# A change to a kernel

A Trainium2 kernel in raw Bass. Each change is traced through the code before it is run; then its result is given, and at the end why.

## The inputs

The reference program's inputs, by name, type and shape:

~~~text
x: float32 [3125, 128]
src: int32 [100000]
dst: int32 [100000]
L0_gnn_kernel: float32 [128, 128]
L0_gnn_kernel_attention: float32 [256, 1]
L1_gnn_Wm1: float32 [256, 256]
L1_gnn_bm1: float32 [256]
L1_gnn_Wm2: float32 [256, 256]
L1_gnn_bm2: float32 [256]
L1_gnn_Wm3: float32 [256, 128]
L1_gnn_bm3: float32 [128]
L1_gnn_Wn1: float32 [256, 256]
L1_gnn_bn1: float32 [256]
L1_gnn_Wn2: float32 [256, 128]
L1_gnn_bn2: float32 [128]
~~~

## The kernel

This version passes the check below. Parts that the changes do not touch are left out, as marked.

~~~python
import concourse.bass as bass
from concourse import mybir
from contextlib import ExitStack
P = 128
N = 3125
D = 128
H = 256
E = 100000
NBLK, BLK = 25, 125
TILES = 784
QROWS, QTILES = 112, 7
REAL_ROWS = E // (QTILES * P)
REST = E - REAL_ROWS * QTILES * P
PAD_DST = N
WIN = 25
SBLK, SW = 5, 625
WM = WIN * SBLK
NWIN = N // WIN
# ... lines 19 to 25 left out
PR = 4
BPT = 4
TURNS_A = (NBLK - 1) // BPT
BANK_BLKS = 3
CH = -(-NBLK // BANK_BLKS)
# ... lines 31 to 41 left out
GROUPS = TILES // GT
GW = 42
# ... lines 44 to 46 left out
NPAD = N + 1 + GW
STEPS = (N + GW) // GW + 1
EPS_ALPHA = 1e-07
EPS_LN = 1e-05
# ... lines 51 to 62 left out
class Counted:
    def __init__(self, ctx, nc, name):
        self.sem = ctx.enter_context(nc.semaphore(name))
        self.n = 0
    def inc(self, instruction, by=1):
# ... lines 68 to 74 stand in the diff
        EL = QTILES * P
        e_src = sb("e_src", [QROWS, EL], i32)
# ... lines 77 to 98 left out
        w_sb = sb("w_sb", [D, D], fp32)
        wT = sb("wT", [D, D], fp32)
        att_sb = sb("att_sb", [D, 2], fp32)
        wk = sb("wk", [D, D + 2], fp32)
        a1b = sb("a1b", [D, P], fp32)
# ... lines 104 to 109 stand in the diff
        keys_read = ctx.enter_context(nc.semaphore("keys_read"))
        loaded = ctx.enter_context(nc.semaphore("loaded"))
        k_turned = ctx.enter_context(nc.semaphore("k_turned"))
        k_copied = ctx.enter_context(nc.semaphore("k_copied"))
        ka_done = ctx.enter_context(nc.semaphore("ka_done"))
        wk_ready = ctx.enter_context(nc.semaphore("wk_ready"))
        x_turned = ctx.enter_context(nc.semaphore("x_turned"))
        x_copied = ctx.enter_context(nc.semaphore("x_copied"))
        h_done = ctx.enter_context(nc.semaphore("h_done"))
# ... lines 119 to 121 left out
        iota_done = ctx.enter_context(nc.semaphore("iota_done"))
# ... lines 123 to 128 left out
        range_back = ctx.enter_context(nc.semaphore("range_back"))
        dst16_ready = ctx.enter_context(nc.semaphore("dst16_ready"))
        dst16_out = ctx.enter_context(nc.semaphore("dst16_out"))
        windows_ready = ctx.enter_context(nc.semaphore("windows_ready"))
        groups_ready = ctx.enter_context(nc.semaphore("groups_ready"))
        tables_out = ctx.enter_context(nc.semaphore("tables_out"))
        tables_back = ctx.enter_context(nc.semaphore("tables_back"))
        passes_done = ctx.enter_context(nc.semaphore("passes_done"))
# ... lines 137 to 142 stand in the diff
            pool.memset(e_src[:, :], 0).then_inc(padded, 1)
            pool.memset(e_dst[:, :], PAD_DST).then_inc(padded, 1)
            pool.memset(onesf[:, :], 1.0).then_inc(iota_done, 1)
            pool.wait_ge(iota_done, 1)
            pool.affine_select(out=T.ident[:, :], in_=onesf[:, :], compare_op=ALU.is_equal, fill=0.0, base=0,
                               pattern=[[-1, P]], channel_multiplier=1).then_inc(iota_done, 1)
            for out, pattern, base, mult in ((up1[:, :], [[1, TILES]], 1, 0), (down[:, :], [[-1, TILES]], TILES, 0),
                                             (edge[:, :], [[WIN, 2]], 0, WIN),
                                             (steps[:, :], [[GW, STEPS]], 0, 0),
                                             (T.iota_n[:, :], [[1, SW + 1]], 0, 0),
                                             (T.iota_m[:, :, :, :], [[WM, WPB], [1, WM + 1], [0, TPT]], 0, 0),
                                             (T.iota_h[:, :, :, :], [[WM, WPB], [1, WM + 1], [0, HEAD]], 0, 0)):
                pool.iota(out, pattern, base=base, channel_multiplier=mult,
                          allow_small_or_imprecise_dtypes=True).then_inc(iota_done, 1)
            pool.memset(ones_n[:, :], 1.0).then_inc(eye_ready, 1)
            pool.wait_ge(eye_ready, 1)
# ... lines 159 to 164 stand in the diff
            for tile, lst in ((e_src, src), (e_dst, dst)):
                sp.dma_start(tile[0:REAL_ROWS, :], lst[0:REAL_ROWS * EL].rearrange("(q n) -> q n", n=EL)).then_inc(edges_in, 16)
                sp.dma_start(tile[REAL_ROWS:REAL_ROWS + 1, 0:REST], lst[REAL_ROWS * EL:E].rearrange("(q n) -> q n", q=1)).then_inc(edges_in, 16)
            sp.dma_start(w_sb[:, :], w0).then_inc(loaded, 16)
            sp.dma_start(att_sb[:, :], att.rearrange("(c f) o -> f (c o)", c=2), allow_slow_non_contiguous=True).then_inc(loaded, 16)
            sp.dma_start(T.x1[:, :, :], x.rearrange("(b n) f -> n b f", b=NBLK)).then_inc(loaded, 16)
# ... lines 171 to 180 left out
            with nc.allow_non_contiguous_dma(reason="a few hundred words"):
                sp.dma_start(scr_win.rearrange("(q c) -> q c", c=1), wtabi[0:NWIN, :], allow_slow_non_contiguous=True).then_inc(tables_out, 16)
            sp.wait_ge(groups_ready, 1)
            sp.dma_start(scr_pass[0, :].rearrange("(q r) -> q r", r=2), gpass[:, :]).then_inc(tables_out, 16)
            sp.dma_start(scr_pass[1, :].rearrange("(q r) -> q r", r=2), gbt[:, 0, :]).then_inc(tables_out, 16)
            sp.wait_ge(tables_out, 48)
            sp.dma_start(T.win_tab[0:1, 0:NWIN], scr_win.rearrange("(o n) -> o n", o=1)).then_inc(tables_back, 16)
            sp.dma_start(prow[0:1, :], scr_pass[0:1, :]).then_inc(tables_back, 16)
            sp.dma_start(T.base_row[0:1, :], scr_pass[1:2, :]).then_inc(tables_back, 16)
# ... lines 190 to 197 stand in the diff
                dve.wait_ge(step_done.sem, step_done.inc(ins))
            dve.wait_ge(edges_in, 64)
            dve.tensor_copy(keys[:, 3, :], e_dst[:, :]).then_inc(keys_ready, 1)
            step(dve.tensor_copy(keys[:, 2, :], e_src[:, :]))
            step(dve.tensor_scalar(e_blk[:, :], keys[:, 2, :], 1678.0, None, ALU.mult))
            step(dve.tensor_single_scalar(e_blk[:, :], e_blk[:, :], 20, ALU.logical_shift_right))
            step(dve.tensor_copy(blkf[:, :], e_blk[:, :]))
            dve.scalar_tensor_tensor(keys[:, 1, :], blkf[:, :], -float(SW), keys[:, 2, :], ALU.mult, ALU.add).then_inc(keys_ready, 1)
# ... lines 206 to 260 left out
        def _(pe):
# ... lines 262 to 291 left out
        def _(act):
            for b in range(NBLK):
                act.wait_ge(x_turned, b + 1)
                act.activation(xT[:, b * BLK:(b + 1) * BLK], psT[1 + b % 3][:, 0:BLK], ACT.Copy).then_inc(x_copied, 1)
            for b in range(NBLK):
                act.wait_ge(h_done, b + 1)
                act.activation(T.hx[:, b + 1, :], psT[b % 4][0:BLK, 0:D + 2], ACT.Copy).then_inc(h_copied, 1)
            for c in range(7):
                n0, n1 = c * 512, min(N, (c + 1) * 512)
                act.wait_ge(s1_done, c + 1)
                act.activation(T.s1r[:, n0:n1], psT[c % 4][:, 0:n1 - n0], ACT.Copy).then_inc(s1_copied, 1)
# ... lines 303 to 321 stand in the diff
        def sem(name):
            return ctx.enter_context(nc.semaphore(name))
        W2 = D + 1
        SWE, WME = SW + 1, WM + 1
        HALF = SWE // 2
        xn = T.x1
        hx, s1r = T.hx, T.s1r
        cnt = sb("cnt", [P, 2, N], fp32)
        pr = sb("pr", [BLK, PR, N], fp32)
# ... lines 331 to 337 left out
        row_at = sb("row_at", [P, 2, GATHERED], i32)
        caps = sb("caps", [BLK, 2], fp32)
# ... lines 340 to 345 stand in the diff
        head_free = sem("head_free")
        row_ready = sem("row_ready")
        apart_ready = sem("apart_ready")
        third_ready = sem("third_ready")
        gathered = [[sem(f"row_in{i}_{k}") for k in range(GATHERED)] for i in range(2)]
# ... lines 351 to 354 left out
        bank_read = sem("bank_read")
# ... lines 356 to 360 left out
        leaky_ready = sem("leaky_ready")
        exp_ready = sem("exp_ready")
# ... lines 363 to 375 stand in the diff
            return range(start, start + BANKS_AT[in_pair]) if v >= 0 else ()
        def blocks(eng, body):
            body(0, -1)
            with eng.Fori(0, TURNS_A, 1) as t:
                t = bounded(t, 0, TURNS_A - 1)
# ... lines 381 to 414 left out
        def _(sp):
            for s in range(2):
                sp.sem_inc(stage_out[s], 16)
            def body(t, v):
                for u in range(WPB):
                    w = (v + 1) * WPB + u
                    if u == 0:
                        sp.wait_ge(prob_ready, (t * BPT + v + 2) * 2)
                        sp.sem_inc(sp_order, 1)
                    sp.wait_ge(bank_read, t * (BPT * WPB) + w + 3)
# ... lines 425 to 435 stand in the diff
            def body(t, v):
                load(t, v, 0, WPB)
                for u in range(WPB):
                    w = (v + 1) * WPB + u
                    first, _ = tiles(u)
                    pool.wait_ge(head_free, t * (BPT * WPB) + w + 1)
                    pool.tensor_copy(row_at[:, w % 2, :], T.n_idx[:, bass.ds(first, GATHERED)]).then_inc(row_ready, 1)
                    pool.wait_ge(row_ready, t * (BPT * WPB) + w + 1)
                    pool.sem_inc(pool_order, 1)
                    for s in range(GATHERED):
# ... lines 446 to 451 stand in the diff
            pe.sem_inc(window_summed, 2)
            pe.sem_inc(ring_free, RING)
            pe.sem_inc(chunk_done, CH)
            def sum_chunk(t, v, c):
                n = (v // 2) * CH + c
                if c in (0, CUT_CH):
                    pe.wait_ge(prob_ready, (t * BPT + 2 * (v // 2)) * 2 + (5 if c == 0 else 6))
                pe.wait_ge(chunk_added, t * (2 * CH) + n + 1)
                first = (v // 2) * 2
                for a, b in enumerate(chunk(c)):
                    for k in range(2):
                        last = pe.matmul(psO[n % 2][0:BLK, a * W2:(a + 1) * W2], pr[:, (first + k) % PR, b * BLK:(b + 1) * BLK],
                                         hx[:, bass.ds(t * BPT + first + k, 1), 0:W2].rearrange("p o w -> p (o w)"), start=(k == 0), stop=(k == 1))
                last.then_inc(chunk_done, 1)
# ... lines 466 to 478 left out
            def tile(n, now, slot, t, v, u):
                bank = psC[((v + 1) * WPB + u) % 2]
                for s in range(TPT):
                    pe.wait_ge(ring_ready[s], now)
                    for k in range(2):
                        last = pe.matmul(bank[0:WME, k, 0:HALF], ring_m[:, bass.ds(slot, 1), :, s].rearrange("p o m -> p (o m)"),
                                         ring_n[:, bass.ds(slot, 1), s, k * HALF:(k + 1) * HALF].rearrange("p o n -> p (o n)"),
                                         start=False, stop=True, skip_group_check=True)
                last.then_inc(ring_free, 1)
            def after(t, v, u):
                w = (v + 1) * WPB + u
                pe.wait_ge(third_ready, t * (BPT * WPB) + w + 2)
                for k in range(2):
                    last = pe.matmul(psC[w % 2][0:WME, k, 0:HALF], head_m[:, w % 2, :, GATHERED], head_n[:, w % 2, GATHERED, k * HALF:(k + 1) * HALF],
# ... lines 493 to 500 stand in the diff
            regs = [act.alloc_register(f"act_win{i}") for i in range(WPB)]
            def apart_of(u, made):
                third = act.snap(act.snap(regs[u % WPB], min_val=0, max_val=PACK * TILES) >> 10, min_val=0, max_val=TILES - 1) + GATHERED
                act.wait_ge(third_ready, made + 1)
                act.activation(apart[:, :], T.iota_n[:, :], ACT.Square, bias=T.edge_keys[:, 1, bass.ds(third, 1)], scale=-1.0).then_inc(apart_ready, 1)
            def third_hot(w, made):
                act.wait_ge(apart_ready, made + 1)
                act.activation(head_n[:, w % 2, GATHERED, :], apart[:, :], ACT.Relu, bias=1.0, scale=-1.0).then_inc(third_ready, 1)
# ... lines 509 to 512 left out
            def body(t, v):
# ... lines 514 to 523 left out
                for u in range(WPB):
# ... lines 525 to 528 left out
                    act.activation(stage[0:WME, w % 2, :].rearrange("p (k n) -> p k n", k=2), psC[w % 2][0:WME, :, 0:HALF], ACT.Copy,
                                   accum_out=T.edges_of[0:WME, bass.ds(t * (BPT * WPB) + w, 1)]).then_inc(bank_read, 1)
                    third_hot(w + 1, made + u)
                    if u == CAP_AT:
                        act.wait_ge(leaky_ready, (t * BPT + v + 2) * 2)
                        act.activation(slot, slot, ACT.Relu, bias=caps[:, 0:1], scale=-1.0).then_inc(capped_ready, 1)
                    if u == EXP_AT:
# ... lines 536 to 543 stand in the diff
                dve.wait_ge(chain.sem, chain.inc(ins))
            dve.memset(caps[:, 0:1], 2.0 * CLIP).then_inc(caps_ready, 1)
            dve.memset(caps[:, 1:2], CLIP).then_inc(caps_ready, 1)
            dve.sem_inc(chunk_added, 2)
            dve.tensor_copy(block_keys[:, 0, :], T.row_keys[:, :, :].rearrange("p c n -> p (c n)")).then_inc(keys_shifted, 1)
            def add_chunk(t, v, c):
                n = (v // 2) * CH + c
                blks = chunk(c)
# ... lines 552 to 587 left out
            def after(t, v, u):
# ... lines 589 to 592 left out
                if u == SHIFT_AT:
                    shift_keys(v)
# ... lines 595 to 603 stand in the diff
                den = T.den[:, blks[0]:blks[-1] + 1]
                step(dve.tensor_scalar(den, acc[:, blks[0]:blks[-1] + 1, D], EPS_ALPHA, None, ALU.add))
                step(dve.reciprocal(den, den))
                for b in blks:
                    last = dve.scalar_tensor_tensor(xn[:, b, :], acc[:, b, 0:D], T.den[:, b:b + 1], xn[:, b, :], ALU.mult, ALU.add)
                step(last)
# ... lines 610 to 777 stand in the diff
        def sb(name, shape, dt):
            return ctx.enter_context(nc.sbuf_tensor(name, shape, dt))
        def sem(name):
            return ctx.enter_context(nc.semaphore(name))
        self.T, self.out = T, out
        self.cuts = [(a * BLK, min(NBLK, a + self.CB) * BLK) for a in range(0, NBLK, self.CB)]
# ... lines 784 to 799 left out
        self.var_ready = sem("var_ready")
        self.std_ready = sem("std_ready")
        self.rows_ready = sem("rows_ready")
        self.out_done = sem("out_done")
        self.chain = Counted(ctx, nc, "chain_u")
    def sync(self, sp):
        T = self.T
        rows = self.out.rearrange("(b n) f -> n b f", b=NBLK)
# ... lines 808 to 811 left out
    def tensor(self, pe):
        T, cuts, psM, psU, psV, msg, u1 = self.T, self.cuts, self.psM, self.psU, self.psV, self.msg, self.u1
# ... lines 814 to 842 left out
    def scalar(self, act):
        T, cuts = self.T, self.cuts
# ... lines 845 to 858 left out
    def vector(self, dve):
        T, cuts, psM, psV = self.T, self.cuts, self.psM, self.psV
        CUTS = len(cuts)
        def step(ins):
            dve.wait_ge(self.chain.sem, self.chain.inc(ins))
        for c in range(CUTS + 4):
            if c < CUTS:
# ... lines 866 to 872 left out
                bs = slice(a // BLK, z // BLK)
# ... lines 874 to 884 left out
            if c >= 4:
                a, z = cuts[c - 4]
                bs = slice(a // BLK, z // BLK)
# ... lines 888 to 892 left out
            if 3 <= c <= CUTS + 2:
                a, z = cuts[c - 3]
                bs = slice(a // BLK, z // BLK)
# ... lines 896 to 907 left out
def messages(nc, T, wm2, bm2, table_a, table_b, scr_dst, bm3, wm3, bn1, wn1, wn2, bn2, out):
    with ExitStack() as ctx:
        def sb(name, shape, dt):
            return ctx.enter_context(nc.sbuf_tensor(name, shape, dt))
        def sem(name):
            return ctx.enter_context(nc.semaphore(name))
# ... lines 914 to 937 left out
        loaded = sem("loaded_m")
# ... lines 939 to 953 left out
        rest_ready = sem("rest_ready_m")
        part2_ready = sem("part2_ready")
        part3_ready = sem("part3_ready")
        bias_ready = sem("bias_ready")
# ... lines 958 to 963 stand in the diff
        block = ctx.enter_context(nc.Block())
# ... lines 965 to 978 left out
        def _(sp):
# ... lines 980 to 990 left out
            def body(n, i, first, last):
                sp.reg_load(regs, T.base_i[0:1, bass.ds(i, GUN)])
                for u in range(GUN):
                    base = sp.snap(regs[u], min_val=0, max_val=N + 1)
# ... lines 995 to 1004 left out
        def _(pool):
            pool.iota(third_i[:, :], [[0, 1]], base=0, channel_multiplier=1).then_inc(setup_done, 1)
            def body(n, i, first, last):
                for u in range(GUN):
                    for k in range(GT):
                        if k % FETCH == 0:
                            pool.wait_ge(idx_ready, (n + u) * (GT // FETCH) + k // FETCH + 1)
                            pool.sem_inc(pool_order, 1)
                        pool.indirect_dma_start(ga[:, u, k, :], None, table_a,
                                                bass.IndirectOffsetOnAxis(ap=idx[:, u, k:k + 1], axis=0)).then_inc(gathered[u][k], 16)
            def end(p):
                pool.wait_ge(tables_next, p + 1)
                pool.sem_inc(pool_order, 1)
            sweeps(pool, None, body, end)
        @block.tensor
        def _(pe):
# ... lines 1021 to 1083 left out
        def _(act):
# ... lines 1085 to 1096 left out
            def part2(n, u, q):
                act.wait_ge(rest_ready, (n + u) * 2 + q + 3)
                act.activation(h2[1][:, u % 2, 2 * q:2 * q + 2, :], rest1[:, u % 2, 2 * q:2 * q + 2, :], ACT.Copy).then_inc(part2_ready, 1)
            def start(n):
                for u in range(GUN):
# ... lines 1102 to 1107 stand in the diff
                    part1(n, u, 0)
                    if not last:
# ... lines 1110 to 1122 left out
        def _(dve):
            def step(ins):
                dve.wait_ge(chain.sem, chain.inc(ins))
# ... lines 1126 to 1164 left out
            def rest(n, u, q):
# ... lines 1166 to 1203 left out
            def end(p):
                dve.wait_ge(agg_added, (p + 1) * GROUPS + 2)
                dve.tensor_scalar(T.edge_keys[:, 3, 0:TILES], T.edge_keys[:, 3, 0:TILES], -float(GW), None, ALU.add).then_inc(sweep_done, 1)
                dve.tensor_scalar(T.neg_base[:, :], T.neg_base[:, :], -float(GW), None, ALU.add).then_inc(sweep_done, 1)
                dve.tensor_scalar(T.base_row[:, :], T.base_row[:, :], float(GW), float(N + 1), ALU.add, ALU.min).then_inc(sweep_done, 1)
                dve.wait_ge(sweep_done, p * 4 + 3)
# ... lines 1210 to 1215 stand in the diff
class Tables:
    pass
def gnn_kernel(nc, x, src, dst, w0, att, wm1, bm1, wm2, bm2, wm3, bm3, wn1, bn1, wn2, bn2, out):
    def dram(name, shape, dt):
        return nc.dram_tensor(name, shape, dt, kind="Internal").ap()
    scr_tile = dram("scr_tile", (2, TILES), fp32)
    scr_dst = dram("scr_dst", (TILES * P,), i16)
    scr_win = dram("scr_win", (NWIN,), i32)
    scr_pass = dram("scr_pass", (2, GROUPS), fp32)
    scr_eye = dram("scr_eye", (SW, SW + 1), bf16)
    table_a = dram("table_a", (N, H), fp32)
    table_b = dram("table_b", (NPAD, 3 * H), bf16)
    with ExitStack() as ctx:
        def sb(name, shape, dt):
            return ctx.enter_context(nc.sbuf_tensor(name, shape, dt))
        T = Tables()
        T.edge_keys = sb("edge_keys", [P, 4, KEYS], fp32)
        T.src_idx = sb("src_idx", [P, TILES], i32)
        T.iota_n = sb("iota_n", [P, SW + 1], i16)
        T.win_tab = sb("win_tab", [1, NWIN + WPB], i32)
        T.base_row = sb("base_row", [1, GROUPS], fp32)
        T.base_i = sb("base_i", [1, GROUPS], i32)
        T.base_all = sb("base_all", [P, GROUPS], fp32)
        T.neg_base = sb("neg_base", [P, GROUPS], fp32)
        T.passes_f = sb("passes_f", [1, 1], fp32)
        T.passes_i = sb("passes_i", [1, 1], i32)
        T.edges_of = sb("edges_of", [P, NWIN], fp32)
        T.ident = sb("ident", [P, P], fp32)
        T.x1 = sb("x1", [BLK, NBLK, D], fp32)
        T.den = sb("den", [BLK, NBLK], fp32)
# ... lines 1246 to 1251 stand in the diff
            T.iota_m = sb_early("iota_m", [P, WPB, WM + 1, TPT], i16)
# ... lines 1253 to 1265 stand in the diff
        T.wa = sb("wa_u", [P, 2, H], fp32)
# ... lines 1267 to 1274 stand in the diff
def kernel(**inputs):
    import numpy as np
# ... lines 1277 to 1288 left out
~~~

## The check

Each version is built for the chip and then run in the instruction-level simulator with its race detector on. The run must end, and the outputs must be finite and agree with the reference within bounds. A version can fail by a data race, a semaphore race, a deadlock, NaN or inf, wrong values, a read of memory that it has not written, or a refusal by the build. The simulator fills memory that was never written with NaN and refuses most reads of bytes that still belong to an earlier tile. The race detector takes semaphore waits and drains, with what follows from them, as order. Queue order serves between TensorE's matmuls and transposes, except in the row-tile case below; on another engine it does not order a compute instruction's write after an earlier compute instruction's read, whatever the distance. It also counts as data races, when nothing orders them, two engines on one PSUM bank and 32-partition quadrant, reads included; two matmuls from different row tiles of one tiling mode into one bank and quadrant; and two Pool instructions in which different Q7 cores both read or both write the same 16 partitions, the cores being counted from each operand's start partition. A wait on an engine's compute instruction covers its earlier compute instructions. Most reads of SBUF or PSUM bytes last written under another tensor's name are refused, padding included.

## Change 1, to the kernel above

~~~diff
--- before.py
+++ after.py
@@ -68,7 +68,7 @@
         instruction.then_inc(self.sem, by)
         self.n += by
         return self.n
-def index_tables(nc, src, dst, x, w0, att, T, scr_tile, scr_dst, scr_win, scr_pass, scr_eye):
+def index_tables(nc, src, dst, x, w0, att, T, scr_tile, scr_dst, scr_win, scr_pass, scr_eye, table_b):
     with ExitStack() as ctx:
         def sb(name, shape, dt):
             return ctx.enter_context(nc.sbuf_tensor(name, shape, dt))
@@ -104,6 +104,7 @@
         xT = sb("xT", [D, N], fp32)
         ones_n = sb("ones_n", [BLK, SW + 1], bf16)
         eye = sb("eye", [BLK, SBLK, SW + 1], bf16)
+        zpad = sb("zpad", [NPAD - N, 3 * H], bf16)
         KB = 3
         psK = [ctx.enter_context(nc.psum_tensor(f"psK{i}", [P, 512], fp32)) for i in range(KB)]
         psT = [ctx.enter_context(nc.psum_tensor(f"psT{i}", [P, 512], fp32)) for i in range(4)]
@@ -137,6 +138,8 @@
         step_done = Counted(ctx, nc, "step_done")
         eye_ready = ctx.enter_context(nc.semaphore("eye_ready"))
         eye_out = ctx.enter_context(nc.semaphore("eye_out"))
+        zpad_ready = ctx.enter_context(nc.semaphore("zpad_ready"))
+        zpad_out = ctx.enter_context(nc.semaphore("zpad_out"))
         block = ctx.enter_context(nc.Block())
         @block.gpsimd
         def _(pool):
@@ -159,6 +162,7 @@
             for k in range(SBLK):
                 pool.affine_select(out=eye[:, k, :], in_=ones_n[:, :], compare_op=ALU.is_equal, fill=0.0, base=k * BLK,
                                    pattern=[[-1, SW + 1]], channel_multiplier=1).then_inc(eye_ready, 1)
+            pool.memset(zpad[:, :], 0.0).then_inc(zpad_ready, 1)
         @block.sync
         def _(sp):
             sp.wait_ge(padded, 2)
@@ -190,8 +194,11 @@
             sp.dma_start(T.base_all[:, :], scr_pass[1:2, :].broadcast_to([P, GROUPS])).then_inc(tables_back, 16)
             sp.wait_ge(eye_ready, 1 + SBLK)
             sp.dma_start(scr_eye.rearrange("(k p) n -> p k n", p=BLK), eye[:, :, :]).then_inc(eye_out, 16)
+            sp.wait_ge(zpad_ready, 1)
+            sp.dma_start(table_b[N:NPAD, :], zpad[:, :]).then_inc(zpad_out, 16)
             sp.wait_ge(eye_out, 16)
             sp.wait_ge(dst16_out, 16)
+            sp.wait_ge(zpad_out, 16)
         @block.vector
         def _(dve):
             def step(ins):
@@ -303,19 +310,7 @@
             act.activation(T.s2_low[:, :], T.hx[:, 1:NBLK + 1, D + 1], ACT.Copy, bias=CLIP, scale=SLOPE)
             act.activation(T.s2_up[:, :], T.hx[:, 1:NBLK + 1, D + 1], ACT.Copy, bias=CLIP)
             act.activation(T.hx[:, :, D:D + 1], onesf[0:BLK, 0:NBLK + 1].rearrange("p (b o) -> p b o", o=1), ACT.Copy)
-def layernorm(dve, step, T, rows, moments_ready, std_ready, cuts, cut_ready):
-    for b in range(NBLK):
-        last = dve.bn_aggr(T.mv[:, b, :], T.stats[:, b, :])
-    step(last)
-    step(dve.tensor_scalar(T.den[:, :], T.mv[:, :, 1], EPS_LN, None, ALU.add))
-    dve.sem_inc(moments_ready, 1)
-    dve.wait_ge(std_ready, 1)
-    step(dve.reciprocal(T.den[:, :], T.std[:, :]))
-    for a, z in cuts:
-        for b in range(a // BLK, z // BLK):
-            last = dve.tensor_scalar(rows[:, b, :], rows[:, b, :], T.mv[:, b, 0:1], T.den[:, b:b + 1], ALU.subtract, ALU.mult)
-        last.then_inc(cut_ready, 1)
-def attention(nc, T, scr_eye):
+def attention(nc, T, scr_eye, wm1, bm1, table_a, table_b):
     with ExitStack() as ctx:
         def sb(name, shape, dt):
             return ctx.enter_context(nc.sbuf_tensor(name, shape, dt))
@@ -340,6 +335,22 @@
         stage = sb("stage", [P, 2, SWE], fp32)
         psC = [ctx.enter_context(nc.psum_tensor(f"psC{i}", [P, 2, 512], fp32)) for i in range(2)]
         psO = [ctx.enter_context(nc.psum_tensor(f"psO{i}", [P, 512], fp32)) for i in range(2)]
+        psX = ctx.enter_context(nc.psum_tensor("psX", [P, 512], fp32))
+        psD = ctx.enter_context(nc.psum_tensor("psD", [P, 512], fp32))
+        NB = 3
+        PAIRS = -(-NBLK // 2)
+        DM = 4
+        DCUTS = -(-WIN // DM)
+        ones = sb("ones_t", [WIN, P], fp32)
+        mask = sb("mask", [P, WIN], fp32)
+        node_has = sb("node_has", [WIN, NWIN], fp32)
+        node_inv = sb("node_inv", [WIN, NWIN], fp32)
+        spread = pr[0:WIN, 2, :].rearrange("p (m w) -> p m w", m=WIN)
+        a_st = pr[:, 3, 0:NB * 2 * H].rearrange("p (s b h) -> p s b h", s=NB, b=2)
+        rest = pr[:, 3, NB * 2 * H:2 * NB * 2 * H].rearrange("p (s b h) -> p s b h", s=NB, b=2)
+        b_st = cnt[0:BLK, 1, 0:NB * 3 * H].bitcast(bf16).rearrange("p (s b c h) -> p s b c h", s=NB, b=2, c=3)
+        w = cnt[:, 1, NB * 3 * H:NB * 3 * H + 2 * H]
+        b1 = cnt[:, 1, NB * 3 * H + 2 * H:NB * 3 * H + 3 * H]
         cleared = sem("cleared")
         caps_ready = sem("caps_ready")
         head_ready = sem("head_ready")
@@ -363,13 +374,33 @@
         prob_ready = sem("prob_ready")
         chunk_done = sem("chunk_done")
         chunk_added = sem("chunk_added")
-        moments_ready = sem("moments_ready")
-        std_ready = sem("std_ready")
+        loaded = sem("loaded_t")
+        mask_ready = sem("mask_ready")
+        nodes_summed = sem("nodes_summed")
+        spread_ready = sem("spread_ready")
+        edges_summed = sem("edges_summed")
+        edges_read = sem("edges_read")
+        var_ready = sem("var_ready_a")
+        std_ready = sem("std_ready_a")
         rows_ready = sem("rows_ready_a")
+        x_turned = sem("x_turned_t")
+        x_copied = sem("x_copied_t")
+        ab_done = sem("ab_done")
+        a_ready = sem("a_ready")
+        part_ready = [sem(f"part_ready{i}") for i in range(3)]
+        rest_ready = [sem(f"rest_ready{i}") for i in range(2)]
+        a_out = [sem(f"a_out{i}") for i in range(NB)]
+        b_out = [sem(f"b_out{i}") for i in range(NB)]
         chain = Counted(ctx, nc, "chain_a")
         block = ctx.enter_context(nc.Block())
         def chunk(c):
             return list(range(c * BANK_BLKS, min(NBLK, (c + 1) * BANK_BLKS)))
+        def pair(g):
+            return list(range(2 * g, min(NBLK, 2 * g + 2)))
+        def pairs_of(c):
+            return [g for g in range(PAIRS) if 0 <= c < CH and pair(g)[-1] // BANK_BLKS == c]
+        def some_nodes(c):
+            return c * DM, min(WIN, (c + 1) * DM)
         def chunks_at(v, u):
             in_pair = (v % 2) * WPB + u
             start = sum(BANKS_AT[:in_pair])
@@ -425,11 +456,34 @@
                     sp.sem_inc(sp_order, 1)
                     sp.dma_start(cnt[u * WIN:(u + 1) * WIN, (v + 1) % 2, :], stage[0:WM, w % 2, 0:SW]).then_inc(stage_out[w % 2], 16)
             blocks(sp, body)
+            sp.wait_ge(prob_ready, 4 + 2 * (NBLK - 1))
+            sp.dma_start(w.rearrange("p (c h) -> p c h", c=2), wm1.rearrange("(c f) h -> f c h", c=2)).then_inc(loaded, 16)
+            sp.dma_start(b1, bm1.rearrange("(o h) -> o h", o=1).broadcast_to([P, H])).then_inc(loaded, 16)
+            for g in range(PAIRS):
+                blks = pair(g)
+                rows = slice(blks[0] * BLK, (blks[-1] + 1) * BLK)
+                sp.wait_ge(a_ready, g + 1)
+                sp.dma_start(table_a[rows, :].rearrange("(b p) h -> p b h", p=BLK), a_st[:, g % NB, 0:len(blks), :]).then_inc(a_out[g % NB], 16)
+                sp.wait_ge(part_ready[2], g + 1)
+                sp.dma_start(table_b[rows, :].rearrange("(b p) h -> p b h", p=BLK),
+                             b_st[:, g % NB, 0:len(blks), :, :].rearrange("p b c h -> p b (c h)")).then_inc(b_out[g % NB], 16)
+            for s in range(NB):
+                stores = (PAIRS - 1 - s) // NB + 1
+                sp.wait_ge(a_out[s], 16 * stores)
+                sp.wait_ge(b_out[s], 16 * stores)
         @block.gpsimd
         def _(pool):
             pool.memset(pr[:, 0, :], 0.0).then_inc(cleared, 1)
             pool.memset(hx[:, 0, :], 0.0).then_inc(cleared, 1)
             pool.memset(acc[:, :, :], 0.0).then_inc(cleared, 1)
+            pool.memset(ones[:, :], 1.0).then_inc(mask_ready, 1)
+            pool.memset(mask[:, :], 1.0).then_inc(mask_ready, 1)
+            pool.wait_ge(mask_ready, 2)
+            pool.affine_select(out=mask[:, :], in_=mask[:, :], compare_op=ALU.is_ge, fill=0.0, base=0,
+                               pattern=[[-SBLK, WIN]], channel_multiplier=1).then_inc(mask_ready, 1)
+            pool.wait_ge(mask_ready, 3)
+            pool.affine_select(out=mask[:, :], in_=mask[:, :], compare_op=ALU.is_ge, fill=0.0, base=SBLK - 1,
+                               pattern=[[SBLK, WIN]], channel_multiplier=-1).then_inc(mask_ready, 1)
             pool.wait_ge(cleared, 3)
             pool.sem_inc(prob_ready, 4)
             load, tiles = window_loads(pool, "pool")
@@ -446,6 +500,14 @@
                         pool.indirect_dma_start(head_n[:, w % 2, s, :], None, scr_eye,
                                                 bass.IndirectOffsetOnAxis(ap=row_at[:, w % 2, s:s + 1], axis=0)).then_inc(gathered[w % 2][s], 16)
             blocks(pool, body)
+            pool.wait_ge(chunk_done, CH + TURNS_A * 2 * CH)
+            pool.wait_ge(spread_ready, 4)
+            pool.tensor_tensor(spread, node_inv[:, :].rearrange("p (o w) -> p o w", o=1).broadcast_to([WIN, WIN, NWIN]),
+                               T.ident[0:WIN, 0:WIN].rearrange("p (m o) -> p m o", o=1).broadcast_to([WIN, WIN, NWIN]), ALU.mult).then_inc(spread_ready, 1)
+            for g in range(PAIRS):
+                s, i = g % NB, len(pair(g))
+                pool.wait_ge(part_ready[1], g + 1)
+                pool.tensor_tensor(rest[:, s, 0:i, :], rest[:, s, 0:i, :], b_st[:, s, 0:i, 1, :], ALU.subtract).then_inc(rest_ready[1], 1)
         @block.tensor
         def _(pe):
             pe.sem_inc(head_free, 2)
@@ -493,8 +555,36 @@
                                      start=False, stop=True, skip_group_check=True)
                 last.then_inc(window_summed, 1)
             blocks(pe, windows(pe, "pe", head, tile, after))
+            pe.wait_ge(mask_ready, 4)
+            pe.wait_ge(bank_read, NWIN + 2)
+            pe.matmul(psD[0:WIN, 0:NWIN], mask[0:WM, :], T.edges_of[0:WM, :], start=True, stop=True).then_inc(nodes_summed, 1)
+            for c in range(2):
+                sum_chunk(TURNS_A, 0, c)
+            pe.wait_ge(loaded, 32)
             for c in range(CH):
-                sum_chunk(TURNS_A, 0, c)
+                if c + 2 < CH:
+                    sum_chunk(TURNS_A, 0, c + 2)
+                pe.wait_ge(rows_ready, c + 1)
+                if c >= 1:
+                    pe.wait_ge(x_copied, c)
+                for a, b in enumerate(chunk(c)):
+                    last = pe.transpose(psX[:, a * BLK:(a + 1) * BLK], xn[:, b, :], T.ident[0:BLK, 0:BLK])
+                last.then_inc(x_turned, 1)
+                pe.wait_ge(x_copied, c + 1)
+                for g in pairs_of(c):
+                    if g >= 2:
+                        pe.wait_ge(rest_ready[0], g - 1)
+                    for i, b in enumerate(pair(g)):
+                        last = pe.matmul(psC[g % 2][0:BLK, i, :], T.x1T[:, b * BLK:(b + 1) * BLK], w, start=True, stop=True)
+                    last.then_inc(ab_done, 1)
+                if c < DCUTS:
+                    a, z = some_nodes(c)
+                    if c == 0:
+                        pe.wait_ge(spread_ready, 5)
+                    else:
+                        pe.wait_ge(edges_read, c)
+                    pe.matmul(psD[:, 0:(z - a) * NWIN], ones[:, :], spread[:, a:z, :].rearrange("p m w -> p (m w)"),
+                              start=True, stop=True).then_inc(edges_summed, 1)
         @block.scalar
         def _(act):
             act.sem_inc(bank_read, 2)
@@ -536,8 +626,34 @@
                         act.wait_ge(capped_ready, t * BPT + v + 2)
                         act.activation(slot, slot, ACT.Exp, bias=caps[:, 1:2], scale=-1.0).then_inc(exp_ready, 1)
             blocks(act, body)
-            act.wait_ge(moments_ready, 1)
-            act.activation(T.std[:, :], T.den[:, :], ACT.Sqrt).then_inc(std_ready, 1)
+            for c in range(CH + 3):
+                for g in pairs_of(c - 3):
+                    s, i = g % NB, len(pair(g))
+                    act.wait_ge(rest_ready[1], g + 1)
+                    act.activation(b_st[:, s, 0:i, 2, :], rest[:, s, 0:i, :], ACT.Copy).then_inc(part_ready[2], 1)
+                if c < CH:
+                    bs = slice(chunk(c)[0], chunk(c)[-1] + 1)
+                    act.wait_ge(var_ready, c + 1)
+                    act.activation(T.std[:, bs], T.den[:, bs], ACT.Sqrt).then_inc(std_ready, 1)
+                if 1 <= c <= CH:
+                    a, z = chunk(c - 1)[0] * BLK, (chunk(c - 1)[-1] + 1) * BLK
+                    act.wait_ge(x_turned, c)
+                    act.activation(T.x1T[:, a:z], psX[:, 0:z - a], ACT.Copy).then_inc(x_copied, 1)
+                if 1 <= c <= DCUTS:
+                    a, z = some_nodes(c - 1)
+                    act.wait_ge(edges_summed, c)
+                    act.activation(T.inv.rearrange("p (w m) -> p m w", m=WIN)[:, a:z, :],
+                                   psD[:, 0:(z - a) * NWIN].rearrange("p (m w) -> p m w", w=NWIN), ACT.Copy).then_inc(edges_read, 1)
+                for g in pairs_of(c - 2):
+                    s, i = g % NB, len(pair(g))
+                    act.wait_ge(rest_ready[0], g + 1)
+                    act.activation(b_st[:, s, 0:i, 1, :], rest[:, s, 0:i, :], ACT.Copy).then_inc(part_ready[1], 1)
+                for g in pairs_of(c - 1):
+                    s, i = g % NB, len(pair(g))
+                    act.wait_ge(ab_done, g + 1)
+                    if g >= NB:
+                        act.wait_ge(b_out[s], 16 * (g // NB))
+                    act.activation(b_st[:, s, 0:i, 0, :], psC[g % 2][0:BLK, 0:i, H:2 * H], ACT.Copy).then_inc(part_ready[0], 1)
         @block.vector
         def _(dve):
             def step(ins):
@@ -595,9 +711,16 @@
                 for c in chunks_at(v, u):
                     add_chunk(t, v, c)
             blocks(dve, windows(dve, "dve", head, tile, after))
+            dve.wait_ge(nodes_summed, 1)
+            dve.tensor_scalar(node_has[:, :], psD[0:WIN, 0:NWIN], 1.0, None, ALU.min).then_inc(spread_ready, 1)
+            dve.tensor_scalar(node_inv[:, :], psD[0:WIN, 0:NWIN], 1.0, None, ALU.max).then_inc(spread_ready, 1)
+            dve.wait_ge(spread_ready, 2)
+            dve.reciprocal(node_inv[:, :], node_inv[:, :]).then_inc(spread_ready, 1)
+            dve.wait_ge(spread_ready, 3)
+            dve.tensor_tensor(node_inv[:, :], node_inv[:, :], node_has[:, :], ALU.mult).then_inc(spread_ready, 1)
             for part in range(2):
                 weigh(TURNS_A, 0, part)
-            for c in range(CH):
+            def sums(c):
                 add_chunk(TURNS_A, 0, c)
                 dve.wait_ge(chunk_added, 2 * TURNS_A * CH + c + 3)
                 blks = chunk(c)
@@ -610,168 +733,36 @@
                 for b in blks:
                     last = dve.bn_stats(T.stats[:, b, :], xn[:, b, :])
                 step(last)
-            layernorm(dve, step, T, xn, moments_ready, std_ready, [(0, N)], rows_ready)
-def node_tables(nc, T, wm1, bm1, table_a, table_b):
-    with ExitStack() as ctx:
-        def sb(name, shape, dt):
-            return ctx.enter_context(nc.sbuf_tensor(name, shape, dt))
-        def sem(name):
-            return ctx.enter_context(nc.semaphore(name))
-        NB = 4
-        PAIRS = -(-NBLK // 2)
-        DM = 4
-        w = sb("wm1_sb", [D, 2, H], fp32)
-        b1 = sb("bm1_sb", [P, H], fp32)
-        a_st = sb("a_st", [BLK, NB, 2, H], fp32)
-        rest = sb("rest", [BLK, NB, 2, 2, H], fp32)
-        b_st = sb("b_st", [BLK, NB, 2, 3, H], bf16)
-        zpad = sb("zpad", [NPAD - N, 3 * H], bf16)
-        psX = [ctx.enter_context(nc.psum_tensor(f"psX{i}", [P, 512], fp32)) for i in range(2)]
-        psN = [ctx.enter_context(nc.psum_tensor(f"psN{i}", [P, 2, 2, H], fp32)) for i in range(2)]
-        psD = [ctx.enter_context(nc.psum_tensor(f"psD{i}", [P, DM, NWIN], fp32)) for i in range(2)]
-        ones = sb("ones_t", [P, P], fp32)
-        mask = sb("mask", [P, WIN], fp32)
-        spread = sb("spread", [WIN, WIN, NWIN], fp32)
-        node_inv = sb("node_inv", [WIN, NWIN], fp32)
-        node_has = sb("node_has", [WIN, NWIN], fp32)
-        loaded = sem("loaded_t")
-        x_turned = sem("x_turned_t")
-        x_copied = sem("x_copied_t")
-        ab_done = sem("ab_done")
-        part_ready = [sem(f"part_ready{i}") for i in range(3)]
-        rest_ready = [sem(f"rest_ready{i}") for i in range(2)]
-        a_ready = sem("a_ready")
-        zpad_ready = sem("zpad_ready")
-        mask_ready = sem("mask_ready")
-        nodes_summed = sem("nodes_summed")
-        spread_ready = sem("spread_ready")
-        edges_summed = sem("edges_summed")
-        edges_read = sem("edges_read")
-        a_out = [sem(f"a_out{i}") for i in range(NB)]
-        b_out = [sem(f"b_out{i}") for i in range(NB)]
-        z_out = sem("z_out")
-        block = ctx.enter_context(nc.Block())
-        def pair(g):
-            return list(range(2 * g, min(NBLK, 2 * g + 2)))
-        @block.sync
-        def _(sp):
-            sp.dma_start(w[:, :, :], wm1.rearrange("(c f) h -> f c h", c=2)).then_inc(loaded, 16)
-            sp.dma_start(b1[:, :], bm1.rearrange("(o h) -> o h", o=1).broadcast_to([P, H])).then_inc(loaded, 16)
-            sp.wait_ge(zpad_ready, 1)
-            sp.dma_start(table_b[N:NPAD, :], zpad[:, :]).then_inc(z_out, 16)
-            for g in range(PAIRS):
-                blks = pair(g)
-                rows = slice(blks[0] * BLK, (blks[-1] + 1) * BLK)
-                sp.wait_ge(a_ready, g + 1)
-                sp.dma_start(table_a[rows, :].rearrange("(b p) h -> p b h", p=BLK), a_st[:, g % NB, 0:len(blks), :]).then_inc(a_out[g % NB], 16)
-                sp.wait_ge(part_ready[2], g + 1)
-                sp.dma_start(table_b[rows, :].rearrange("(b p) h -> p b h", p=BLK),
-                             b_st[:, g % NB, 0:len(blks), :, :].rearrange("p b c h -> p b (c h)")).then_inc(b_out[g % NB], 16)
-            sp.wait_ge(z_out, 16)
-            for s in range(NB):
-                stores = (PAIRS - 1 - s) // NB + 1
-                sp.wait_ge(a_out[s], 16 * stores)
-                sp.wait_ge(b_out[s], 16 * stores)
-        @block.gpsimd
-        def _(pool):
-            pool.memset(ones[:, :], 1.0).then_inc(mask_ready, 1)
-            pool.memset(T.agg[:, :, :], 0.0)
-            pool.wait_ge(mask_ready, 1)
-            pool.affine_select(out=mask[:, :], in_=ones[:, 0:WIN], compare_op=ALU.is_ge, fill=0.0, base=0,
-                               pattern=[[-SBLK, WIN]], channel_multiplier=1).then_inc(mask_ready, 1)
-            pool.wait_ge(mask_ready, 2)
-            pool.affine_select(out=mask[:, :], in_=mask[:, :], compare_op=ALU.is_ge, fill=0.0, base=SBLK - 1,
-                               pattern=[[SBLK, WIN]], channel_multiplier=-1).then_inc(mask_ready, 1)
-        def some_nodes(c):
-            return c * DM, min(WIN, (c + 1) * DM)
-        def tables(pe, g):
-            pe.wait_ge(x_copied, pair(g)[-1] + 1)
-            if g >= 2:
-                pe.wait_ge(rest_ready[0], g - 1)
-            for i, b in enumerate(pair(g)):
-                last = pe.matmul(psN[g % 2][0:BLK, i, :, :].rearrange("p c h -> p (c h)"), T.x1T[:, b * BLK:(b + 1) * BLK],
-                                 w[:, :, :].rearrange("p c h -> p (c h)"), start=True, stop=True)
-            last.then_inc(ab_done, 1)
-        def spread_edges(pe, c):
-            a, z = some_nodes(c)
-            if c == 0:
-                pe.wait_ge(spread_ready, 5)
-            if c >= 2:
-                pe.wait_ge(edges_read, c - 1)
-            pe.matmul(psD[c % 2][:, 0:z - a, :].rearrange("p m w -> p (m w)"), ones[0:WIN, :],
-                      spread[:, a:z, :].rearrange("p m w -> p (m w)"), start=True, stop=True).then_inc(edges_summed, 1)
-        @block.tensor
-        def _(pe):
-            pe.wait_ge(mask_ready, 3)
-            pe.matmul(psD[0][0:WIN, 0, :], mask[0:WM, :], T.edges_of[0:WM, :], start=True, stop=True).then_inc(nodes_summed, 1)
-            pe.wait_ge(loaded, 32)
-            for g in range(PAIRS + 1):
-                if g < PAIRS:
-                    for b in pair(g):
-                        if b >= 2:
-                            pe.wait_ge(x_copied, b - 1)
-                        pe.transpose(psX[b % 2][:, 0:BLK], T.x1[:, b, :], T.ident[0:BLK, 0:BLK]).then_inc(x_turned, 1)
-                if g >= 1:
-                    tables(pe, g - 1)
-                if g % 2 == 1:
-                    spread_edges(pe, g // 2)
-        @block.scalar
-        def _(act):
-            for g in range(PAIRS + 3):
-                if g < PAIRS:
-                    for b in pair(g):
-                        act.wait_ge(x_turned, b + 1)
-                        act.activation(T.x1T[:, b * BLK:(b + 1) * BLK], psX[b % 2][:, 0:BLK], ACT.Copy).then_inc(x_copied, 1)
-                for k in range(3):
-                    n = g - 1 - k
-                    if not 0 <= n < PAIRS:
-                        continue
-                    s, i = n % NB, len(pair(n))
-                    if k == 0:
-                        act.wait_ge(a_ready, n + 1)
-                        if n >= NB:
-                            act.wait_ge(b_out[s], 16 * (n // NB))
-                        source = psN[n % 2][0:BLK, 0:i, 1, :]
-                    else:
-                        act.wait_ge(rest_ready[k - 1], n + 1)
-                        source = rest[:, s, 0:i, k - 1, :]
-                    act.activation(b_st[:, s, 0:i, k, :], source, ACT.Copy).then_inc(part_ready[k], 1)
-                if g % 2 == 0 and 2 <= g <= PAIRS + 1:
-                    c = g // 2 - 1
-                    a, z = some_nodes(c)
-                    act.wait_ge(edges_summed, c + 1)
-                    act.activation(T.inv[:, :].rearrange("p (w m) -> p m w", m=WIN)[:, a:z, :], psD[c % 2][:, 0:z - a, :], ACT.Copy).then_inc(edges_read, 1)
-        @block.vector
-        def _(dve):
-            dve.memset(zpad[:, :], 0.0).then_inc(zpad_ready, 1)
-            dve.wait_ge(nodes_summed, 1)
-            dve.tensor_scalar(node_has[:, :], psD[0][0:WIN, 0, :], 1.0, None, ALU.min).then_inc(spread_ready, 1)
-            dve.tensor_scalar(node_inv[:, :], psD[0][0:WIN, 0, :], 1.0, None, ALU.max).then_inc(spread_ready, 1)
-            dve.wait_ge(spread_ready, 2)
-            dve.reciprocal(node_inv[:, :], node_inv[:, :]).then_inc(spread_ready, 1)
-            dve.wait_ge(spread_ready, 3)
-            dve.tensor_tensor(node_inv[:, :], node_inv[:, :], node_has[:, :], ALU.mult).then_inc(spread_ready, 1)
-            dve.wait_ge(spread_ready, 4)
-            dve.tensor_tensor(spread[:, :, :], node_inv[:, :].rearrange("p (o w) -> p o w", o=1).broadcast_to([WIN, WIN, NWIN]),
-                              T.ident[0:WIN, 0:WIN].rearrange("p (m o) -> p m o", o=1).broadcast_to([WIN, WIN, NWIN]), ALU.mult).then_inc(spread_ready, 1)
-            dve.wait_ge(loaded, 32)
-            for g in range(PAIRS + 1):
-                if g < PAIRS:
-                    s, i = g % NB, len(pair(g))
-                    dve.wait_ge(ab_done, g + 1)
-                    if g >= NB:
-                        dve.wait_ge(a_out[s], 16 * (g // NB))
-                    dve.tensor_tensor(a_st[:, s, 0:i, :], psN[g % 2][0:BLK, 0:i, 0, :],
-                                      b1[0:BLK, :].rearrange("p (o h) -> p o h", o=1).broadcast_to([BLK, i, H]), ALU.add).then_inc(a_ready, 1)
-                    dve.wait_ge(part_ready[0], g + 1)
-                    if g >= NB:
-                        dve.wait_ge(part_ready[2], g - NB + 1)
-                    dve.tensor_tensor(rest[:, s, 0:i, 0, :], psN[g % 2][0:BLK, 0:i, 1, :], b_st[:, s, 0:i, 0, :], ALU.subtract).then_inc(rest_ready[0], 1)
-                if g >= 1:
-                    n = g - 1
-                    s, i = n % NB, len(pair(n))
-                    dve.wait_ge(part_ready[1], n + 1)
-                    dve.tensor_tensor(rest[:, s, 0:i, 1, :], rest[:, s, 0:i, 0, :], b_st[:, s, 0:i, 1, :], ALU.subtract).then_inc(rest_ready[1], 1)
+                for b in blks:
+                    last = dve.bn_aggr(T.mv[:, b, :], T.stats[:, b, :])
+                step(last)
+                dve.tensor_scalar(den, T.mv[:, blks[0]:blks[-1] + 1, 1], EPS_LN, None, ALU.add).then_inc(var_ready, 1)
+            def normalise(c):
+                blks = chunk(c)
+                dve.wait_ge(std_ready, c + 1)
+                den = T.den[:, blks[0]:blks[-1] + 1]
+                step(dve.reciprocal(den, T.std[:, blks[0]:blks[-1] + 1]))
+                for b in blks:
+                    last = dve.tensor_scalar(xn[:, b, :], xn[:, b, :], T.mv[:, b, 0:1], T.den[:, b:b + 1], ALU.subtract, ALU.mult)
+                last.then_inc(rows_ready, 1)
+            def tables(g):
+                s, i = g % NB, len(pair(g))
+                dve.wait_ge(ab_done, g + 1)
+                if g >= NB:
+                    dve.wait_ge(a_out[s], 16 * (g // NB))
+                dve.tensor_tensor(a_st[:, s, 0:i, :], psC[g % 2][0:BLK, 0:i, 0:H],
+                                  b1[0:BLK, :].rearrange("p (o h) -> p o h", o=1).broadcast_to([BLK, i, H]), ALU.add).then_inc(a_ready, 1)
+                dve.wait_ge(part_ready[0], g + 1)
+                if g >= NB:
+                    dve.wait_ge(part_ready[2], g - NB + 1)
+                dve.tensor_tensor(rest[:, s, 0:i, :], psC[g % 2][0:BLK, 0:i, H:2 * H], b_st[:, s, 0:i, 0, :], ALU.subtract).then_inc(rest_ready[0], 1)
+            for c in range(CH + 2):
+                if c < CH:
+                    sums(c)
+                if 1 <= c <= CH:
+                    normalise(c - 1)
+                for g in pairs_of(c - 2):
+                    tables(g)
 class Update:
     CB = 4
     def __init__(self, nc, ctx, T, out, ps1, ps2, psA):
@@ -958,6 +949,7 @@
         chain = Counted(ctx, nc, "chain_m")
         agg_summed = sem("agg_summed")
         agg_added = sem("agg_added")
+        agg_cleared = sem("agg_cleared")
         sweep_done = sem("sweep_done")
         tables_next = sem("tables_next")
         update = Update(nc, ctx, T, out, ps1, ps2, psA)
@@ -1102,6 +1094,8 @@
                     for k in range(0, GT, FETCH):
                         act.activation(idx[:, u, k:k + FETCH], T.src_idx[:, u * GT + k:u * GT + k + FETCH], ACT.Copy).then_inc(idx_ready, 1)
                 high(n, 0)
+            agg_flat = T.agg[:, :, :].rearrange("p k n -> p (k n)")
+            act.activation(agg_flat, T.ident[:, 0:1].broadcast_to([P, 2 * NPAD]), ACT.Copy, scale=0.0).then_inc(agg_cleared, 1)
             def body(n, i, first, last):
                 for u in range(GUN):
                     act.wait_ge(agg_summed, n + u + 1)
@@ -1210,6 +1204,7 @@
                 dve.tensor_copy(T.base_i[:, :], T.base_row[:, :]).then_inc(sweep_done, 1)
                 dve.wait_ge(sweep_done, p * 4 + 4)
                 dve.sem_inc(tables_next, 1)
+            dve.wait_ge(agg_cleared, 1)
             sweeps(dve, start, body, end)
             dve.wait_ge(later_in, 96)
             update.vector(dve)
@@ -1246,6 +1241,9 @@
         T.std = sb("std", [BLK, NBLK], fp32)
         T.stats = sb("stats", [BLK, NBLK, 6], fp32)
         T.mv = sb("mv", [BLK, NBLK, 2], fp32)
+        T.x1T = sb("x1T", [D, N], fp32)
+        T.hx_inv = sb("hx_inv", [P, N + 2 * (D + 2)], fp32)
+        T.inv = T.hx_inv[:, 0:N]
         with ExitStack() as early:
             def sb_early(name, shape, dt):
                 return early.enter_context(nc.sbuf_tensor(name, shape, dt))
@@ -1253,13 +1251,12 @@
             T.iota_h = sb_early("iota_h", [P, WPB, WM + 1, HEAD], i16)
             T.n_idx = sb_early("n_idx", [P, KEYS], i32)
             T.row_keys = sb_early("row_keys", [P, 2, KEYS], i16)
-            T.hx = sb_early("hx", [BLK, NBLK + 1, D + 2], fp32)
-            T.s1r = sb_early("s1r", [P, N], fp32)
+            T.hx = T.hx_inv[0:BLK, N - (NBLK - 1) * (D + 2):N + 2 * (D + 2)].rearrange("p (b w) -> p b w", w=D + 2)
+            T.s1r = T.x1T
             T.s2_low = sb_early("s2_low", [BLK, NBLK], fp32)
             T.s2_up = sb_early("s2_up", [BLK, NBLK], fp32)
-            index_tables(nc, src, dst, x, w0, att, T, scr_tile, scr_dst, scr_win, scr_pass, scr_eye)
-            attention(nc, T, scr_eye)
-        T.x1T = sb("x1T", [D, N], fp32)
+            index_tables(nc, src, dst, x, w0, att, T, scr_tile, scr_dst, scr_win, scr_pass, scr_eye, table_b)
+            attention(nc, T, scr_eye, wm1, bm1, table_a, table_b)
         T.agg = sb("agg", [P, 2, NPAD], fp32)
         T.w3 = sb("w3_u", [P, 2, D], fp32)
         T.b3 = sb("b3_u", [D, 1], fp32)
@@ -1267,8 +1264,6 @@
         T.ba = sb("ba_u", [P, 2], fp32)
         T.wb = sb("wb_u", [P, 2, D], fp32)
         T.bb = sb("bb_u", [P, D], fp32)
-        T.inv = sb("inv", [P, N], fp32)
-        node_tables(nc, T, wm1, bm1, table_a, table_b)
         messages(nc, T, wm2, bm2, table_a, table_b, scr_dst, bm3, wm3, bn1, wn1, wn2, bn2, out)
 _INS = ["x", "src", "dst", "L0_gnn_kernel", "L0_gnn_kernel_attention", "L1_gnn_Wm1", "L1_gnn_bm1", "L1_gnn_Wm2",
         "L1_gnn_bm2", "L1_gnn_Wm3", "L1_gnn_bm3", "L1_gnn_Wn1", "L1_gnn_bn1", "L1_gnn_Wn2", "L1_gnn_bn2"]
~~~

### Trace

1. Hunks in order.
- `index_tables` gains `table_b`, `zpad` [43, 768] bf16, `zpad_ready` and `zpad_out`; Pool clears `zpad` and SP stores it to `table_b[N:NPAD]`.
- `layernorm` is removed; `attention` gains `wm1`, `bm1` and both tables.
- New `psX`, `psD`, `NB = 3`, `ones`, `mask`, `node_has`, `node_inv`; views `spread` (`pr` slot 2), `a_st` and `rest` (`pr` slot 3), `b_st`, `w` and `b1` (`cnt` slot 1).
- New semaphores and the helpers `pair`, `pairs_of`, `some_nodes`.
- SP tail: loads `w` and `b1`, stores the tables.
- Pool: builds `mask`, `spread` and the second `rest`.
- PE tail: node sums, `sum_chunk`, transposes into `psX`, table matmuls into `psC`, spreads into `psD`.
- ACT tail: Sqrt per chunk, copies out of `psX`, `psD`, `psC` and `rest`.
- DVE tail: `node_inv`, `sums`, `normalise`, `tables`; `node_tables` is removed.
- `messages`: ACT clears `T.agg` under `agg_cleared`.
- `gnn_kernel`: `T.hx` and `T.inv` share `hx_inv`; `T.s1r` is `T.x1T`.

2. Constants. CH = 9, TURNS_A = 6, PAIRS = 13, DCUTS = 7, NWIN = 125, WM = 125, NPAD = 3168. The last blocks of pairs 0 to 12 are 1, 3, 5, ..., 23, 24. So `pairs_of` gives 0:[0], 1:[1,2], 2:[3], 3:[4,5], 4:[6], 5:[7,8], 6:[9], 7:[10,11], 8:[12].

3. Space and shapes. The printed PSUM tensors are `psC` 2 × 2 banks, `psO` 2, `psX` 1 and `psD` 1, which makes 8 of 8. `rest` ends at column 3072 of 3125. `b_st` has 2304 fp32 = 4608 bf16 = 3·2·3·256. `w` is 2304:2816 and `b1` is 2816:3072. `spread` is 25·125 = 3125. `T.hx` runs from 3125 − 3120 = 5 to 3385, which is 26·130. In SBUF, `x1T` replaces `s1r` and `hx_inv` replaces `hx`; the new tiles add under 2 KiB per partition. The SBUF total cannot be formed from the printed lines.

4. Is `cnt` slot 1 free when `w` lands? Block t·4+v+1 uses slot `(v + 1) % 2`, so block 23 uses slot 1 and block 24 uses slot 0. `prob_ready` starts at 4 and the final `sum_chunk` waits for 54, which means two increments per block. `sp.wait_ge(prob_ready, 4 + 2 * (NBLK - 1))` is 52, reached once blocks 0 to 23 are weighed. The body of `weigh` is left out; the count fits.

5. Are `pr` slots 2 and 3 free? The final `sum_chunk(TURNS_A, 0, c)` has `first = 0` and reads slots 0 and 1 and `hx` blocks 24 and 25. Pool waits on `chunk_done` for 9 + 6·18 = 117, which covers every `sum_chunk` matmul of the loop, before it writes `spread`. DVE writes slot 3 after `ab_done`, a later PE instruction. Both reuses are ordered.

6. `T.inv` over `T.hx`. Block 24 starts at 5 + 24·130 = 3125, just past `T.inv`. Blocks 0 to 23 are last read by the matmuls of the loop, and `act.wait_ge(edges_summed, c)` waits on a later PE instruction. `T.x1T` over `s1r` is written after `x_turned`, which follows `rows_ready`, which follows the last `weigh` on DVE. Each view keeps its tensor's name.

7. `psD` and `psX`. The node-sum matmul waits on `mask_ready` 4 and `bank_read` 127 (2 + 125). The two DVE reads of `psD` give `spread_ready` 1 and 2, and Pool gives the fifth increment. PE overwrites `psD` after `spread_ready` 5, then after `edges_read` c. `psX` holds up to 375 columns; PE waits on `x_copied` c before it rewrites them, and ACT waits on `x_turned`. Neither bank has two unordered users.

8. `psC` in the tail. Pair g is written to `psC[g % 2][0:BLK, i, :]`, one whole bank per block, with columns 0:256 and 256:512 in the same bank. It has these readers:
- ACT: `act.wait_ge(ab_done, g + 1)`, then a copy of `psC[g % 2][0:BLK, 0:i, H:2 * H]`, which increments `part_ready[0]`.
- DVE, first read: `dve.wait_ge(ab_done, g + 1)`, then the `a_st` add from `psC[g % 2][0:BLK, 0:i, 0:H]`, which increments `a_ready`.
- DVE, second read: after `dve.wait_ge(part_ready[0], g + 1)`, so it is ordered after ACT.
The removed `node_tables` had `act.wait_ge(a_ready, n + 1)` in front of this ACT copy. The new code has `ab_done` there. Does another chain order the ACT copy against the first DVE read?

9. Pair 0 by hand. ACT trip c = 1 runs Sqrt of chunk 1 (`std_ready` 2), the `psX` copy (`x_copied` 1), the `psD` copy (`edges_read` 1), and then the `psC[0]` copy. Its waits are `var_ready` 2, `x_turned` 1, `edges_summed` 1 and `ab_done` 1. `var_ready` 2 comes from `sums(1)` and `x_turned` 1 follows `normalise(0)`, both on DVE trip 1. None of them follows `tables(0)`, which runs on DVE trip 2. In the other direction, DVE trip 2 runs `sums(2)`, `normalise(1)` and `tables(0)`. `normalise(1)` waits on `std_ready` 2, the first ACT instruction of that trip. `ab_done` 1 follows `x_copied` 1, the second. `sums(2)` depends on `sum_chunk` 2, issued by PE before the transposes of chunk 0. The `a_out` wait is skipped for g < 3. No wait of DVE reaches the fourth ACT instruction before the `a_st` add. The two engines read both banks of `psC[0]`, partitions 0 to 124, with no order between them. The Trainium skill, PSUM — Partial Sum Buffer, states that ScalarE and VectorE reads of one bank and quadrant collide even on disjoint columns, and the check counts such reads as a data race.

10. Later pairs. For g = 6, the ACT copy ends trip 5 and `tables(6)` is on DVE trip 6 after `std_ready` 6, the Sqrt of ACT trip 5. `tables(5)` waited only for `part_ready[0]` 6, the copy of pair 5. `a_out[0]` 32 follows the store of pair 3. The gap is the same there, and again for g = 12.

11. Does anything block before pair 0? PE's `sum_chunk` 2 needs `chunk_added` 111 = 2 + 108 + 1, given by `sums(0)`. `rows_ready` 1 needs `std_ready` 1, which needs `var_ready` 1. `loaded` 32 needs SP, whose two loads wait for `prob_ready` 52 (step 4). Each is met in turn, so pair 0 is reached. Further on, g = 2 needs `rest_ready[0]` 1 from DVE trip 2, and g = 5 needs 4 from DVE trip 4, whose `part_ready[0]` 4 comes on ACT trip 3. ACT's `b_out` wait for g = 3 follows the `part_ready[2]` copy at the start of the same trip. These trips show no cycle.

12. Remaining places. `zpad` is stored after `zpad_ready` and awaited through `zpad_out`. The Pool steps on `mask` wait for 2 and 3 in turn, and Pool touches no PSUM. The clear of `T.agg` writes 0 × `ident`, which is finite, over all 6336 columns, and DVE waits on `agg_cleared` before `sweeps`. Rewrites of `rest` and `b_st` slots wait on `part_ready[2]` and `b_out`.

13. Weighing. The views fit, the reuses of `cnt`, `pr`, `hx` and `s1r` are ordered, and the traced trips do not deadlock. A refusal for space would come earlier, but the printed sizes do not point to one. The missing order between the ACT copy and the DVE `a_st` add on `psC[0]` holds on every schedule. The forecast is a data race, a PSUM bank conflict, first at pair 0 of the attention tail.

Verdict before the run: it fails with a data race (chance of passing: 4 in 100).

### Result

The version failed with a data race.

~~~text
PsumBankConflict: PSUM bank conflict (core 0): Activation READ(psC0) and the earlier DVE READ(psC0) both use PSUM bank 0, partitions 0-31, and nothing orders them: the earlier instruction is DVE instruction #1347 and engine Activation is only synchronized with DVE instructions through #1329.
Prior Instruction I-6769 : DVE TensorTensor wait:S[ab_done]>=1 out=[dt.float32@pr_set+9375:[[12500, 125], [1, 512]]] in=[dt.float32@psC0_set:[[1024, 125], [512, 2], [1, 256]], dt.float32@cnt_set+5941:[[6250, 125], [0, 2], [1, 256]]] op=AluOpType.add  update:S[a_ready]++1
Current Instruction I-4334 : ACT Activation wait:S[ab_done]>=1 out=[dt.bfloat16@cnt_set+6250:[[12500, 125], [768, 2], [1, 256]]] in=[dt.float32@psC0_set+256:[[1024, 125], [512, 2], [1, 256]], 0, 1, 0] func=ActivationFunctionType.Copy  update:S[part_ready0]++1
~~~

## Trying a fix

Steps 8 and 9 found this. Activation's I-4334 is the pair 0 copy from psC0, DVE's I-6769 the a_st add, each behind only ab_done 1; Activation is synchronized through DVE #1329, short of #1347. ACT must wait on the add's own a_ready, as the removed code did.

~~~diff
--- before.py
+++ after.py
@@ -651,5 +651,5 @@
                 for g in pairs_of(c - 1):
                     s, i = g % NB, len(pair(g))
-                    act.wait_ge(ab_done, g + 1)
+                    act.wait_ge(a_ready, g + 1)
                     if g >= NB:
                         act.wait_ge(b_out[s], 16 * (g // NB))
~~~

Every psC read of a pair becomes a chain: add, a_ready, ACT copy, part_ready[0], subtraction. The new risk is deadlock. For a pair of chunk k, ACT waits on trip k + 1, but tables(g) on DVE trip k + 2 needs only the Sqrt, the x1T copy and part_ready[2] of pair g - 3, all issued earlier by that trip. The counts match at one a_ready per pair. A fault hidden in left-out lines or later in the tail remains possible. Chance of passing: 85 in 100.

The patched version passed the check.

The pass confirms that waiting on `a_ready` orders ACT's copy after DVE's add for the check, without a deadlock; the patched version was not run on a chip. It cures the fault: the two reads of a pair can no longer overlap. The forecast's "needs only the Sqrt, the x1T copy and part_ready[2]" is too narrow: for g ≥ `NB` the add also waits on `a_out[s]`, and its `ab_done` for g ≥ 2 follows `rest_ready[0]` g − 1. From the pairs of chunk 1 on, `ab_done` also comes behind the earlier spread matmuls in PE's queue, with their waits on `spread_ready` and `edges_read`.

## Why change 1 failed

The rule comes from the check and from the Trainium skill, PSUM — Partial Sum Buffer: two engines on one bank and quadrant collide, reads and disjoint columns included. In the passing kernel the same layout in `psN` was protected by `act.wait_ge(a_ready, n + 1)`. On a chip, overlapping reads would raise `PSUM_COLLISION` and mostly return wrong data, by that page (not run).

The trace in hindsight. The forecast was right. Step 8 found the dropped `a_ready` wait, and step 9 decided the case by following ACT trip 1 and DVE trip 2 for pair 0. Step 4 rested on the left-out body of `weigh`, step 6 on left-out lines for the last read of `s1r`, and step 7 on left-out lines for the 125 increments of `bank_read`. The patched version keeps those reuses and the same tiles and passes, which settles them and the SBUF total of step 3 for the check. The failing run stopped before the gaps at pairs 6 and 12 in step 10; the repaired wait stands in front of every pair's copy, so it covers them too.

To carry over. When a tail is merged or rescheduled and two engines read one matmul result from PSUM, compare each reader's wait with the one it replaced. Readers released by the same TensorE semaphore need either an order between them or separate banks or 32-partition quadrants, since separate columns of one bank and quadrant still collide.
